# A change to a kernel

A Trainium2 kernel in raw Bass. Each change is traced through the code before it is run; then its result is given, and at the end why.

## The inputs

The reference program's inputs, by name, type and shape:

~~~text
x: float32 [64, 128, 128]
ctx_768: float32 [64, 77, 96]
L0_xattn_w_q: float32 [128, 1024]
L0_xattn_w_kv: float32 [96, 2048]
L0_xattn_w_out: float32 [1024, 128]
L0_xattn_b_out: float32 [128]
L0_ffn_router_w: float32 [8, 128]
L0_ffn_w1: float32 [8, 176, 128]
L0_ffn_w2: float32 [8, 128, 176]
L0_ffn_w3: float32 [8, 176, 128]
L0_ffn_sw1: float32 [176, 128]
L0_ffn_sw2: float32 [128, 176]
L0_ffn_sw3: float32 [176, 128]
~~~

## The kernel

This version passes the check below. Parts that the changes do not touch are left out, as marked.

~~~python
import numpy as np
import concourse.bass as bass
from concourse import mybir
from contextlib import ExitStack
NB, NQ, D = 64, 128, 128
NK, DC = 77, 96
H, DH = 16, 64
E, I, TOPK = 8, 176, 2
GB = 4
NG = NB // GB
HK = H * NK
KR = 96
FU = (E + 1) * I
FC = -(-FU // 128)
FP = FC * 128
FL = FU - (FC - 1) * 128
SP = [(0, 6), (6, 12), (12, 16)]
CP = [(0, GB), (GB, 34), (34, NB)]
OP = [(0, 6), (6, 11), (11, 16)]
GR = 16
EPS = 1e-5
VBOOST = 128.0
TINY = 2.0 ** -60
BIG = 3.0e38
def program(nc, x_d, ctx_d, wq_d, wk_d, wv_d, wo_d, bo_d, rw_d, w1_d, w3_d, w2_d, sel_d,
            ident_d, rank_d, out_d):
    F, R, HF, BF, U = (mybir.dt.float32, mybir.dt.float32r, mybir.dt.float16, mybir.dt.bfloat16,
                       mybir.dt.uint32)
    ACT, ALU, AX = mybir.ActivationFunctionType, mybir.AluOpType, mybir.AxisListType
    ds = bass.ds
    stack = ExitStack()
    with stack:
        def sb(name, shape, dt=F):
            return stack.enter_context(nc.sbuf_tensor(name, shape, dt))
        def bank(name):
            return stack.enter_context(nc.psum_tensor(name, [128, 512], F))
        def sem(name):
            return stack.enter_context(nc.semaphore(name))
        X = sb("X", [128, NB, D])
        ctx_rows = sb("ctx_raw", [128, NB * NK])
# ... lines 41 to 51 left out
        P = sb("P", [128, 2, HK])
        v_hi = sb("v_hi", [KR, 2, H, DH + 1], HF)
        v_lo = sb("v_lo", [KR, 2, H, DH + 1], HF)
        O = sb("O", [128, 2, H * DH])
        OT = sb("OT", [128, 2, 8, NQ])
# ... lines 57 to 62 left out
        ve = sb("ve", [128, 1])
        rstd = sb("rstd", [128, 2])
        half = sb("half", [128, 4])
        ident = sb("ident", [128, 128])
        w1_hi = sb("w1_hi", [128, FP], R)
        w1_lo = sb("w1_lo", [128, FP], R)
        w3_hi = sb("w3_hi", [128, FP - 128], R)
        w3_lo = sb("w3_lo", [128, FP - 128], R)
        rw = sb("rw", [128, E])
        rw_hi = sb("rw_hi", [128, E], R)
        rw_lo = sb("rw_lo", [128, E], R)
        sel = sb("sel", [128, FP], BF)
        amax = sb("amax", [128, 4])
        amall = sb("amall", [128, 4])
        sc = sb("sc", [128, 8])
        rank = sb("rank", [128, GB, E])
        gT = sb("gT", [128, 2 * GB * NQ], BF)
        NT = GB * NQ
        LAG = 3
        HS, HP = 3, LAG
        with ExitStack() as phase_a:
            def early(name, shape, dt=F):
                return phase_a.enter_context(nc.sbuf_tensor(name, shape, dt))
            G = early("G", [128, 2 * GB, H, NK])
# ... lines 87 to 98 left out
        P_flat = P[:, :, :].rearrange("p a n -> p (a n)")
        wv_raw, wo_raw = P_flat[0:DC, 0:H * DH], P_flat[:, H * DH:2 * H * DH]
        w1_raw = pt_hi[:, :, :].rearrange("p a n -> p (a n)").bitcast(F)
        w3_raw = pt_lo[:, :, :].rearrange("p a n -> p (a n)").bitcast(F)
        G_flat = G[:, :, :, :].rearrange("p b h k -> p (b h k)")
        w2_raw = hid[:, :, :].rearrange("p c n -> p (c n)")[:, 0:FP]
        x2T_hi, x2T_lo = a_hi, a_lo
        x2 = ctx_rows[:, 0:NT].rearrange("p (b n) -> p b n", b=GB)
        gate_rows = ctx_rows[:, NT:2 * NT].rearrange("p (b n) -> p b n", b=GB)
        lgT = ctx_rows[0:E, 2 * NT:3 * NT]
        small = ctx_rows[:, 3 * NT:4 * NT]
        y_T = OT[:, 1, :, :].rearrange("p c n -> p (c n)")[:, 0:NT]
        SB = [bank(f"S{p}") for p in range(3)]
        QB = [bank(f"Q{p}") for p in range(2)]
        WB = [bank(f"W{p}") for p in range(3)]
        names = ("ld_x0 ld_x1 ld_x2 ld_ctx0 ld_ctx1 ld_ctx2 ld_qk0 ld_qk1 ld_wv ld_wo ld_w1 ld_w3 ld_rw ld_id ld_sel ld_w2 ld_bo "
                 "ld_rank st_out amax_zero amax_done amax_all scale_step wv_lo_done wo_done a_mm a_hi_done a_lo_done wv_hi_done "
                 "w1_hi_done w3_hi_done w2_hi_done w2_lo_done rw_hi_done w_lo_done half_set ones_set pt_zero "
                 "s_S s_V s_G s_O s_PT s_T s_out s_xT "
                 "a_G a_Vhi a_exp a_PThi a_T a_xT a_cg a_cv "
                 "d_max d_sub d_Vlo d_rec d_On d_PTlo d_res d_bn d_aggr d_xln d_cg d_cv p_ve p_rstd p_xb "
                 "b_x2T b_lgT b_lg b_gT b_a b_b b_g b_y b_yt "
                 "c_x2hi c_lgT c_gT c_silu c_hid c_yT r_hid v_x2lo v_bn v_aggr v_x2 v_gate v_step v_gated v_hid v_out q_rstd q_ve gt_zero").split()
        s = {n: sem(n) for n in names}
        FIRST, LOOP0, LOOP1, LAST = -GB, GB, NB - 2 * GB, NB + 1
        HEAD = NB - GB
        def on(t, lo, hi):
            return not isinstance(t, int) or lo <= t < hi
        def at_slot(t, *which):
            return isinstance(t, int) and t in which
        def wait(eng, name, value):
            if not isinstance(value, int) or value > 0:
                eng.wait_ge(s[name], value)
        def apart(eng):
            eng.nop(nofuse=True)
        def buffer(c, n):
            return c % n if c < FC - 1 else n
        def past(g, c, n):
            return FC * g + (0 if c == FC - 1 else c - n + (c >= n))
        def slots(eng, slot):
            for t in range(FIRST, LOOP0):
                slot(t, t % GB)
            with eng.Fori(1, LOOP1 // GB) as g:
                for j in range(GB):
                    slot(g * GB + j, j)
            for t in range(LOOP1, LAST + 1):
                slot(t, t % GB)
        def q_bank(j, c):
            return (5 * j + (0, 1, 3, 4)[c]) % 2
        def misc(g):
            return WB[0] if isinstance(g, int) and g == 0 else QB[1]
        def up_banks(c):
            if c in (0, FC - 1):
                return SB[(2, 0)[c > 0]], SB[0]
            return (SB[0], SB[2]) if c % 2 == 0 else (SB[1], QB[0])
        def x_bank(j):
            return (5 * j + 2) % 2
        block = stack.enter_context(nc.Block())
        @block.sync
        def _(sp):
# ... lines 159 to 167 left out
            sp.dma_start(X[:, 0:GB, :], x_d[:, 0:GB, :]).then_inc(s["ld_x0"], 16)
            sp.dma_start(ident[:, :], ident_d).then_inc(s["ld_id"], 16)
            sp.dma_start(bo[:, :], bo_d).then_inc(s["ld_bo"], 16)
            sp.dma_start(rw[:, :], rw_d).then_inc(s["ld_rw"], 16)
            sp.dma_start(wo_raw, wo_d).then_inc(s["ld_wo"], 16)
            sp.dma_start(X[:, GB:2 * GB, :], x_d[:, GB:2 * GB, :]).then_inc(s["ld_x1"], 16)
            sp.dma_start(X[:, 2 * GB:, :], x_d[:, 2 * GB:, :]).then_inc(s["ld_x2"], 16)
            sp.dma_start(rank[:, :, :], rank_d).then_inc(s["ld_rank"], 16)
            sp.wait_ge(s["s_S"], 3 * HEAD)
            sp.dma_start(w2_raw, w2_d).then_inc(s["ld_w2"], 16)
            with sp.Fori(0, NG) as g:
                sp.wait_ge(s["v_out"], g + 1)
                sp.dma_start(out_d[:, ds(g * GB, GB), :], X[:, ds(g * GB, GB), :]).then_inc(s["st_out"], 16)
            sp.wait_ge(s["st_out"], 16 * NG)
        @block.gpsimd
        def _(pool):
            pool.dma_start(sel[:, :], sel_d).then_inc(s["ld_sel"], 16)
            pool.memset(half[:, :], -0.5).then_inc(s["half_set"], 1)
            pool.memset(amax[:, :], 0.0).then_inc(s["amax_zero"], 1)
            pool.memset(v_lo[:, :, :, :], 0.0).then_inc(s["ones_set"], 1)
            pool.memset(v_hi[:, :, :, :], 1.0).then_inc(s["ones_set"], 1)
            pool.wait_ge(s["amax_done"], 4)
            nc.gpsimd.partition_all_reduce(amall[:, :], amax[:, :], 128, bass.bass_isa.ReduceOp.max).then_inc(s["amax_all"], 1)
            pool.wait_ge(s["half_set"], 1)
            def spread(g):
                pool.wait_ge(s["v_aggr"], g + 1)
                apart(pool)
                pool.tensor_scalar(small[:, 12:12 + GB], small[:, 1:2 * GB:2], EPS, 1.0, ALU.add, ALU.mult).then_inc(s["q_ve"], 1)
                pool.wait_ge(s["q_ve"], g + 1)
                pool.tensor_tensor(small[:, 8:8 + GB], small[:, 12:12 + GB], half[:, :], ALU.pow).then_inc(s["q_rstd"], 1)
            def slot(t, j):
                if on(t, -2, NB - 2):
                    wait(pool, "d_aggr", t + 3)
                    apart(pool)
                    pool.tensor_scalar(ve[:, 0:1], mv[:, j % 2, 1:2], EPS, 1.0, ALU.add, ALU.mult).then_inc(s["p_ve"], 1)
                    pool.wait_ge(s["p_ve"], t + 3)
                    pool.tensor_tensor(rstd[:, j % 2:j % 2 + 1], ve[:, 0:1], half[:, 0:1], ALU.pow).then_inc(s["p_rstd"], 1)
                if at_slot(t, FIRST + 3):
                    pool.wait_ge(s["w_lo_done"], 2)
                    pool.wait_ge(s["p_rstd"], 2)
                    pool.memset(w1_raw[64:KR, :], 0.0).then_inc(s["pt_zero"], 1)
                    pool.memset(w3_raw[64:KR, :], 0.0).then_inc(s["pt_zero"], 1)
                    pool.wait_ge(s["pt_zero"], 2)
                if on(t, 1, NB + 1):
                    if isinstance(t, int):
                        pool.wait_ge(s[("ld_x0", "ld_x1", "ld_x2")[min((t - 1) // GB, 2)]], 16)
                    if at_slot(t, 1):
                        pool.wait_ge(s["ld_bo"], 16)
                    if at_slot(t, LOOP0 - 1):
                        pool.wait_ge(s["ld_x2"], 16)
                    wait(pool, "d_res", t - 2)
                    k = (j + 1) % 2
                    pool.tensor_tensor(xb[:, k:k + 1, :], X[:, ds(t - 1, 1), :], bo[:, :].rearrange("p (a n) -> p a n", a=1),
                                       ALU.add).then_inc(s["p_xb"], 1)
                if at_slot(t, HEAD):
                    spread(0)
            slots(pool, slot)
            def group(g, more):
                for c in range(FC):
                    pool.wait_ge(s["c_hid"], FC * g + c + 1)
                    k = buffer(c, HP)
                    pool.tensor_tensor(hid_lo[:, k, :], hid[:, buffer(c, HS), :], hid_hi[:, k, :].bitcast(F),
                                       ALU.subtract).then_inc(s["r_hid"], 1)
                    if more and c == 0:
                        spread(g + 1)
            group(0, True)
            with pool.Fori(1, NG - 1) as g:
                group(g, True)
            group(NG - 1, False)
        @block.scalar
        def _(act):
            for q in range(4):
                act.wait_ge(s["a_mm"], q + 1)
                act.activation(a_hi[0:DC, q * 512:(q + 1) * 512], [*SB, QB[0]][q][0:DC, :], ACT.Copy,
                               scale=DH ** -0.5).then_inc(s["a_hi_done"], 1)
            def x2_high(g):
                act.wait_ge(s["b_x2T"], g + 1)
                wait(act, "b_a", FC * (g - 1))
                apart(act)
                act.activation(x2T_hi[:, ds(g % 2 * NT, NT)], misc(g)[:, :], ACT.Copy).then_inc(s["c_x2hi"], 1)
            def logits_out(g):
                act.wait_ge(s["b_lgT"], g + 1)
                act.activation(lgT, misc(g)[0:E, :], ACT.Copy).then_inc(s["c_lgT"], 1)
            def gates_out(g):
                act.wait_ge(s["b_gT"], g + 1)
                apart(act)
                act.activation(gT[:, ds(g % 2 * NT, NT)], misc(g)[:, :], ACT.Copy).then_inc(s["c_gT"], 1)
            def slot(t, j):
                def context_high(t):
                    if isinstance(t, int):
                        act.wait_ge(s["ld_ctx0" if t == FIRST else "ld_ctx1"], 16)
                        if t == 0:
                            act.wait_ge(s["ld_ctx2"], 16)
                    wait(act, "s_G", 4 * (t + 4))
                    apart(act)
                    act.activation(cg_hi[:, :], ctx_raw[:, ds((t + 4) * NK, GB * NK)], ACT.Copy).then_inc(s["a_cg"], 1)
                if at_slot(t, FIRST):
                    context_high(t)
                if on(t, -1, NB - 1):
                    wait(act, "s_V", 2 * t)
                    apart(act)
                    act.activation(cv_hi[:, (j + 1) % 2, :], ctx_raw[:, ds((t + 1) * NK, NK)], ACT.Copy).then_inc(s["a_cv"], 1)
                def v_high(k):
                    wait(act, "s_V", 2 * t + k + 1)
                    if k == 0:
                        wait(act, "s_O", 3 * (t - 1))
                    act.activation(v_hi[0:NK, j % 2, 8 * k:8 * k + 8, 0:DH],
                                   WB[k][0:NK, :].rearrange("p (h n) -> p h n", h=8), ACT.Copy).then_inc(s["a_Vhi"], 1)
                def exps(p):
                    lo, hi = SP[p]
                    wait(act, "d_sub", 3 * t + p + 1)
                    act.activation(P[:, j % 2, lo * NK:hi * NK], P[:, j % 2, lo * NK:hi * NK], ACT.Exp).then_inc(s["a_exp"], 1)
                def g_out(k):
                    wait(act, "s_G", 4 * (t + 4) + k + 1)
                    if k == 0 and j == 0:
                        wait(act, "s_S", 3 * t)
                    half_ = (t // GB + 1) % 2 if isinstance(t, int) else ((t + 4) // GB) % 2
                    apart(act)
                    act.activation(G[:, ds(half_ * GB, GB), 4 * j + k, :],
                                   WB[(2, 0, 1, 0)[k]][:, 0:GB * NK].rearrange("p (b n) -> p b n", b=GB),
                                   ACT.Copy).then_inc(s["a_G"], 1)
                def pt_high(c):
                    wait(act, "s_PT", 4 * t + c + 1)
                    if c == 0:
                        wait(act, "s_O", 3 * (t - 1))
                        if at_slot(t, 0, 1):
                            act.wait_ge(s["pt_zero"], 2)
                    act.activation(pt_hi[0:NK, j % 2, c * 512:(c + 1) * 512], QB[q_bank(j, c)][0:NK, :],
                                   ACT.Copy).then_inc(s["a_PThi"], 1)
                def oT(k):
                    wait(act, "s_T", 2 * (t - 1) + k + 1)
                    wait(act, "s_out", t - 2)
                    act.activation(OT[:, (j + 1) % 2, 4 * k:4 * k + 4, :],
                                   WB[1 + k][:, :].rearrange("p (c n) -> p c n", c=4), ACT.Copy).then_inc(s["a_T"], 1)
                now, gon, old = on(t, 0, NB), on(t, FIRST, NB - GB), on(t, 1, NB + 1)
                if now:
# ... lines 304 to 316 left out
                if on(t, -1, NB - 1):
                    wait(act, "s_xT", t + 2)
                    wait(act, "s_S", 3 * t)
                    act.activation(xT[:, (j + 1) % 2, :], QB[x_bank(j)][:, 0:NQ], ACT.Copy).then_inc(s["a_xT"], 1)
                if gon:
                    g_out(3)
                if on(t + 1, FIRST, NB - GB) and j == GB - 1:
                    context_high(t + 1)
                if now:
                    pt_high(2); pt_high(3)
                if old:
                    oT(0); oT(1)
                if at_slot(t, HEAD + 2):
                    x2_high(0)
                if at_slot(t, HEAD + 3):
                    logits_out(0)
                if at_slot(t, HEAD + 4):
                    act.wait_ge(s["ld_w2"], 16)
                    act.wait_ge(s["s_S"], 3 * NB)
                    act.activation(w2_hi[:, :], w2_raw, ACT.Copy).then_inc(s["w2_hi_done"], 1)
                if at_slot(t, FIRST, FIRST + 1):
                    w, hi, raw = (("w1", w1_hi, w1_raw), ("w3", w3_hi, w3_raw))[t - FIRST]
                    act.wait_ge(s["ld_" + w], 16)
                    act.activation(hi[:, :], raw[:, 0:hi.shape[1]], ACT.Copy).then_inc(s[w + "_hi_done"], 1)
                if at_slot(t, FIRST + 1):
                    act.wait_ge(s["ld_rw"], 16)
                    act.activation(rw_hi[:, :], rw[:, :], ACT.Copy).then_inc(s["rw_hi_done"], 1)
                if at_slot(t, FIRST + 2):
                    act.wait_ge(s["scale_step"], 7)
                    act.wait_ge(s["ld_wv"], 16)
                    act.activation(wv_hi[:, :], wv_raw, ACT.Copy, scale=sc[0:DC, 4:5]).then_inc(s["wv_hi_done"], 1)
                    act.wait_ge(s["ld_wo"], 16)
                    act.activation(wo[:, :, :], wo_raw.rearrange("p (c n) -> p c n", c=8), ACT.Copy,
                                   scale=sc[:, 5:6]).then_inc(s["wo_done"], 1)
            slots(act, slot)
            def chunk(g, c):
                wait(act, "v_gated", FC * g + max(c - 1, 0))
                act.wait_ge(s["b_a"], FC * g + c + 1)
                act.activation(silu[:, c % 2, :], up_banks(c)[0][:, :], ACT.Silu).then_inc(s["c_silu"], 1)
            def hid_high(g, c):
                wait(act, "b_y", past(g, c, HP))
                act.wait_ge(s["v_hid"], FC * g + c + 1)
                act.activation(hid_hi[:, buffer(c, HP), :], hid[:, buffer(c, HS), :], ACT.Copy).then_inc(s["c_hid"], 1)
            def result_out(g):
                act.wait_ge(s["b_y"], FC * (g + 1))
                act.activation(y_T, WB[2][:, :], ACT.Copy).then_inc(s["c_yT"], 1)
            def group(g, more):
                for c in range(FC):
                    if c == LAG and (not isinstance(g, int) or g > 0):
                        result_out(g - 1)
                    chunk(g, c)
                    if more and c == 12:
                        gates_out(g + 1)
                    if c > 0:
                        hid_high(g, c - 1)
                    elif not isinstance(g, int) or g > 0:
                        hid_high(g - 1, FC - 1)
                    if more and c == 4:
                        x2_high(g + 1)
                    if more and c == 5:
                        logits_out(g + 1)
            gates_out(0)
            group(0, True)
            with act.Fori(1, NG - 1) as g:
                group(g, True)
            group(NG - 1, False)
            hid_high(NG - 1, FC - 1)
            result_out(NG - 1)
        @block.vector
        def _(dve):
            for q in range(4):
                dve.wait_ge(s["a_hi_done"], q + 1)
                dve.scalar_tensor_tensor(a_lo[0:DC, q * 512:(q + 1) * 512], [*SB, QB[0]][q][0:DC, :], DH ** -0.5,
                                         a_hi[0:DC, q * 512:(q + 1) * 512].bitcast(F), ALU.mult,
                                         ALU.subtract).then_inc(s["a_lo_done"], 1)
            def scales():
                dve.wait_ge(s["amax_zero"], 1)
                for k, (name, of) in enumerate((("ctx0", 0), ("wv", 3), ("ctx1", 1), ("ctx2", 2))):
                    dve.wait_ge(s["ld_" + name], 16)
                    data = wv_raw if of == 3 else ctx_raw[:, CP[of][0] * NK:CP[of][1] * NK]
                    dve.tensor_reduce(amax[0:DC, of:of + 1], data, AX.X, ALU.max,
                                      apply_absolute_value=True).then_inc(s["amax_done"], 1)
                dve.wait_ge(s["amax_all"], 1)
                dve.tensor_reduce(sc[:, 0:1], amall[:, 0:3], AX.X, ALU.max).then_inc(s["scale_step"], 1)
# ... lines 401 to 412 left out
            def step(ins, g):
                ins.then_inc(s["v_step"], 1)
                steps.append(1)
                dve.wait_ge(s["v_step"], g * STEPS + len(steps))
            STEPS = 15
            def moments(g):
                for i in range(GB):
                    dve.bn_stats(small[:, 16 + 6 * i:22 + 6 * i],
                                 X[:, ds(g * GB + i, 1), :].rearrange("p a n -> p (a n)")).then_inc(s["v_bn"], 1)
                dve.wait_ge(s["v_bn"], GB * (g + 1))
                apart(dve)
                for i in range(GB):
                    last = dve.bn_aggr(small[:, 2 * i:2 * i + 2], small[:, 16 + 6 * i:22 + 6 * i])
                last.then_inc(s["v_aggr"], 1)
            def norm(g):
                wait(dve, "b_x2T", g)
                dve.wait_ge(s["v_aggr"], g + 1)
                dve.wait_ge(s["q_rstd"], g + 1)
                for i in range(GB):
                    last = dve.tensor_scalar(x2[:, i:i + 1, :], X[:, ds(g * GB + i, 1), :], small[:, 2 * i:2 * i + 1],
                                             small[:, 8 + i:9 + i], ALU.subtract, ALU.mult)
                last.then_inc(s["v_x2"], 1)
            def x2_low(g):
                dve.wait_ge(s["c_x2hi"], g + 1)
                dve.tensor_tensor(x2T_lo[:, ds(g % 2 * NT, NT)], misc(g)[:, :], x2T_hi[:, ds(g % 2 * NT, NT)].bitcast(F),
                                  ALU.subtract).then_inc(s["v_x2lo"], 1)
            at = [64 + 32 * i for i in range(8)]
            tile = lambda n: small[:, at[n]:at[n] + GB * E].rearrange("p (b e) -> p b e", e=E)
            lg, eq, pick, pick2, rest, part = (tile(n) for n in range(6))
            bf, bf2 = (small[:, at[n]:at[n] + GB * E // 2].bitcast(BF).rearrange("p (b e) -> p b e", e=E) for n in (6, 7))
            best, best_rank = small[:, 48:48 + GB], small[:, 52:52 + GB]
            hi, mid, lo = (gate_rows[:, :, GR * n:GR * n + E] for n in range(3))
            def wide(tiles):
                return tiles.unsqueeze(2).broadcast_to([128, GB, E])
            def ties(of, g):
                step(dve.tensor_reduce(best, of, AX.X, ALU.max), g)
                step(dve.tensor_tensor(eq, of, wide(best), ALU.is_equal), g)
            def first(into, g):
                step(dve.tensor_tensor(eq, eq, rank[:, :, :], ALU.mult), g)
                step(dve.tensor_reduce(best_rank, eq, AX.X, ALU.max), g)
                step(dve.tensor_tensor(into, eq, wide(best_rank), ALU.is_equal), g)
            PARTS = 6
            def gates(g, part_):
                if part_ == 0:
                    steps.clear()
                    dve.wait_ge(s["b_lg"], g + 1)
                    step(dve.tensor_copy(lg, misc(g)[:, 0:GB * E].rearrange("p (b e) -> p b e", e=E)), g)
                    ties(lg, g)
# ... lines 461 to 476 left out
                    dve.tensor_tensor(part, pick, bf, ALU.subtract).then_inc(s["v_gate"], 1)
                    dve.tensor_copy(hi, bf).then_inc(s["v_gate"], 1)
                    dve.wait_ge(s["v_gate"], 5 * g + 2)
                    dve.tensor_copy(bf2, part).then_inc(s["v_gate"], 1)
                    dve.wait_ge(s["v_gate"], 5 * g + 3)
                    dve.tensor_tensor(lo, part, bf2, ALU.subtract).then_inc(s["v_gate"], 1)
                    dve.tensor_copy(mid, bf2).then_inc(s["v_gate"], 1)
            def slot(t, j):
                def context_low(t):
                    wait(dve, "a_cg", (t + 8) // GB)
                    dve.tensor_tensor(cg_lo[:, :], ctx_raw[:, ds((t + 4) * NK, GB * NK)], cg_hi[:, :].bitcast(F),
                                      ALU.subtract).then_inc(s["d_cg"], 1)
                if at_slot(t, FIRST):
                    context_low(t)
                def piece_max(p):
                    lo, hi = SP[p]
                    wait(dve, "s_S", 3 * t + p + 1)
                    dve.tensor_reduce(top[:, j % 2, lo:hi], SB[p][:, 0:(hi - lo) * NK].rearrange("p (h k) -> p h k", k=NK),
                                      AX.X, ALU.max).then_inc(s["d_max"], 1)
                def piece_sub(p):
                    lo, hi = SP[p]
                    wait(dve, "d_max", 3 * t + p + 1)
                    if p == 0:
                        wait(dve, "s_PT", 4 * (t - 1))
                        if at_slot(t, 0, 1):
                            dve.wait_ge(s["wv_lo_done"], 1)
                            dve.wait_ge(s["wo_done"], 1)
                    dve.tensor_tensor(P[:, j % 2, lo * NK:hi * NK].rearrange("p (h k) -> p h k", k=NK),
                                      SB[p][:, 0:(hi - lo) * NK].rearrange("p (h k) -> p h k", k=NK),
                                      top[:, j % 2, lo:hi].unsqueeze(2).broadcast_to([128, hi - lo, NK]),
                                      ALU.subtract).then_inc(s["d_sub"], 1)
                def v_low(k):
                    wait(dve, "a_Vhi", 2 * t + k + 1)
                    dve.tensor_tensor(v_lo[0:NK, j % 2, 8 * k:8 * k + 8, 0:DH],
                                      WB[k][0:NK, :].rearrange("p (h n) -> p h n", h=8),
                                      v_hi[0:NK, j % 2, 8 * k:8 * k + 8, 0:DH], ALU.subtract).then_inc(s["d_Vlo"], 1)
                def piece(p):
                    lo, hi = OP[p]
                    return SB[p][:, 0:(hi - lo) * (DH + 1)].rearrange("p (h n) -> p h n", n=DH + 1)
                def sums(p):
                    lo, hi = OP[p]
                    wait(dve, "s_O", 3 * (t - 1) + p + 1)
                    dve.reciprocal(rec[:, (j + 1) % 2, lo:hi].unsqueeze(2), piece(p)[:, :, DH:DH + 1]).then_inc(s["d_rec"], 1)
                def normed(p):
                    lo, hi = OP[p]
                    wait(dve, "d_rec", 3 * (t - 1) + p + 1)
                    wait(dve, "s_T", 2 * (t - 2))
                    dve.tensor_tensor(O[:, (j + 1) % 2, lo * DH:hi * DH].rearrange("p (h n) -> p h n", n=DH),
                                      piece(p)[:, :, 0:DH],
                                      rec[:, (j + 1) % 2, lo:hi].unsqueeze(2).broadcast_to([128, hi - lo, DH]),
                                      ALU.mult).then_inc(s["d_On"], 1)
                def pt_low(c):
                    wait(dve, "a_PThi", 4 * t + c + 1)
                    dve.tensor_tensor(pt_lo[0:NK, j % 2, c * 512:(c + 1) * 512], QB[q_bank(j, c)][0:NK, :],
                                      pt_hi[0:NK, j % 2, c * 512:(c + 1) * 512], ALU.subtract).then_inc(s["d_PTlo"], 1)
# ... lines 532 to 550 left out
                if on(t, -1, NB - 1):
                    wait(dve, "a_cv", t + 2)
                    dve.tensor_tensor(cv_lo[:, (j + 1) % 2, :], ctx_raw[:, ds((t + 1) * NK, NK)],
                                      cv_hi[:, (j + 1) % 2, :].bitcast(F), ALU.subtract).then_inc(s["d_cv"], 1)
                if on(t, -2, NB - 2):
                    if isinstance(t, int):
                        dve.wait_ge(s[("ld_x0", "ld_x1", "ld_x2")[min((t + 2) // GB, 2)]], 16)
                    if at_slot(t, LOOP0 - 1):
                        dve.wait_ge(s["ld_x2"], 16)
                    dve.bn_stats(bn[:, :], X[:, ds(t + 2, 1), :].rearrange("p a n -> p (a n)")).then_inc(s["d_bn"], 1)
                    dve.wait_ge(s["d_bn"], t + 3)
                    apart(dve)
# ... lines 563 to 565 left out
                if at_slot(t, HEAD):
                    dve.memset(gate_rows[:, :, :], 0.0).then_inc(s["gt_zero"], 1)
                    moments(0)
                    dve.wait_ge(s["gt_zero"], 1)
                    dve.memset(gate_rows[:, :, E:E + 1], 1.0).then_inc(s["gt_zero"], 1)
                if at_slot(t, HEAD + 1):
                    norm(0)
                if on(t, 0, NB):
                    pt_low(2); pt_low(3)
                if at_slot(t, HEAD + 2):
                    x2_low(0)
                if at_slot(t, HEAD + 4):
                    dve.wait_ge(s["ld_rank"], 16)
                    for part_ in range(PARTS - 1):
                        gates(0, part_)
                if at_slot(t, FIRST):
                    scales()
                if at_slot(t, FIRST + 1, FIRST + 2):
                    w, hi, lo, raw = (("w1", w1_hi, w1_lo, w1_raw), ("w3", w3_hi, w3_lo, w3_raw))[t - FIRST - 1]
                    dve.wait_ge(s[w + "_hi_done"], 1)
                    dve.tensor_tensor(lo[:, :], raw[:, 0:hi.shape[1]], hi[:, :].bitcast(F), ALU.subtract).then_inc(s["w_lo_done"], 1)
                if at_slot(t, FIRST + 2):
                    dve.wait_ge(s["rw_hi_done"], 1)
                    dve.tensor_tensor(rw_lo[:, :], rw[:, :], rw_hi[:, :].bitcast(F), ALU.subtract).then_inc(s["w_lo_done"], 1)
                    dve.wait_ge(s["wv_hi_done"], 1)
                    dve.scalar_tensor_tensor(wv_lo[:, :], wv_raw, sc[0:DC, 4:5], wv_hi[:, :].bitcast(F), ALU.mult,
                                             ALU.subtract).then_inc(s["wv_lo_done"], 1)
            slots(dve, slot)
            def chunk(g, c, more):
                wait(dve, "r_hid", past(g, c, HS))
                if c == 0:
                    wait(dve, "v_hid", FC * g)
                dve.wait_ge(s["b_g"], FC * g + c + 1)
                dve.wait_ge(s["c_silu"], FC * g + c + 1)
                dve.tensor_tensor(gated[:, c % 2, :], WB[c % 2][:, :], silu[:, c % 2, :], ALU.mult).then_inc(s["v_gated"], 1)
                if more and c >= FC - 1 - PARTS and c < FC - 1:
                    gates(g + 1, c - (FC - 1 - PARTS))
                if c < FC - 1:
                    dve.wait_ge(s["b_b"], (FC - 1) * g + c + 1)
                dve.wait_ge(s["v_gated"], FC * g + c + 1)
                if c < FC - 1:
                    out, up, gate = hid[:, buffer(c, HS), :], up_banks(c)[1][:, :], gated[:, c % 2, :]
                else:
                    out, up, gate = hid[0:64, HS, :], up_banks(c)[1][64:128, :], gated[0:64, c % 2, :]
                dve.tensor_tensor(out, up, gate, ALU.mult).then_inc(s["v_hid"], 1)
            def group(g, more):
                for c in range(FC):
                    chunk(g, c, more)
                    if more and c == 0:
                        moments(g + 1)
                    if more and c == 2:
                        norm(g + 1)
                    if c == LAG and (not isinstance(g, int) or g > 0):
                        result(g - 1)
                    if more and c == 4:
                        x2_low(g + 1)
            def result(g):
                dve.wait_ge(s["b_yt"], g + 1)
                dve.tensor_tensor(X[:, ds(g * GB, GB), :], QB[1][:, :].rearrange("p (b n) -> p b n", b=GB),
                                  X[:, ds(g * GB, GB), :], ALU.add).then_inc(s["v_out"], 1)
            gates(0, PARTS - 1)
            dve.wait_ge(s["w2_hi_done"], 1)
            dve.wait_ge(s["s_O"], 3 * NB)
            dve.tensor_tensor(w2_lo[:, :], w2_raw, w2_hi[:, :].bitcast(F), ALU.subtract).then_inc(s["w2_lo_done"], 1)
            dve.wait_ge(s["w2_lo_done"], 1)
            dve.memset(hid[64:128, HS, :], 0.0)
            group(0, True)
# ... lines 633 to 637 left out
        def _(pe):
            for q in range(4):
                pe.wait_ge(s["ld_qk0" if q == 0 else "ld_qk1"], 32)
                for i in range(4):
                    h = 4 * q + i
                    last = pe.matmul([*SB, QB[0]][q][0:DC, i * D:(i + 1) * D], wk_raw[:, h * DC:(h + 1) * DC],
                                     wq_raw[:, h * D:(h + 1) * D], start=True, stop=True)
                last.then_inc(s["a_mm"], 1)
            pe.wait_ge(s["a_lo_done"], 4)
            def three(out, w_hi, w_lo, m_hi, m_lo):
                pe.matmul(out, w_hi, m_hi, start=True, stop=False)
                pe.matmul(out, w_hi, m_lo, start=False, stop=False)
                return pe.matmul(out, w_lo, m_hi, start=False, stop=True)
            def x2_turn(g):
                pe.wait_ge(s["v_x2"], g + 1)
                wait(pe, "v_out", g - 1)
                for i in range(GB):
                    last = pe.transpose(misc(g)[:, i * NQ:(i + 1) * NQ], x2[:, i, :], ident[:, :])
                last.then_inc(s["b_x2T"], 1)
            def logits(g):
                pe.wait_ge(s["v_x2lo"], g + 1)
                at = ds(g % 2 * NT, NT)
                three(misc(g)[0:E, :], rw_hi[:, :], rw_lo[:, :], x2T_hi[:, at], x2T_lo[:, at]).then_inc(s["b_lgT"], 1)
            def logits_turn(g):
                pe.wait_ge(s["c_lgT"], g + 1)
                apart(pe)
                for i in range(GB):
                    last = pe.transpose(misc(g)[:, i * E:(i + 1) * E], lgT[:, i * NQ:(i + 1) * NQ], ident[0:E, 0:E])
                last.then_inc(s["b_lg"], 1)
            def gates_turn(g):
                pe.wait_ge(s["v_gate"], 5 * g + 5)
                for i in range(GB):
                    last = pe.transpose(misc(g)[:, i * NQ:(i + 1) * NQ], gate_rows[:, i, :], ident[:, :])
                last.then_inc(s["b_gT"], 1)
            def slot(t, j):
                def scores():
                    wait(pe, "a_xT", t + 1)
                    wait(pe, "a_G", 4 * (t - j) + 16)
                    half_ = (t // GB) % 2 if isinstance(t, int) else (t // GB) % 2
                    for p, (lo, hi) in enumerate(SP):
                        wait(pe, "d_On", 3 * (t - 2) + p + 1)
                        pe.matmul(SB[p][:, 0:(hi - lo) * NK], xT[:, j % 2, :],
                                  G_flat[:, ds((half_ * GB + j) * HK + lo * NK, (hi - lo) * NK)],
                                  start=True, stop=True).then_inc(s["s_S"], 1)
                def values(k):
                    wait(pe, "d_cv", t + 1)
                    if k == 0 and at_slot(t, HEAD + 3):
                        pe.wait_ge(s["v_x2lo"], 1)
                    if k == 0:
                        wait(pe, "a_G", 4 * (t + 4) if on(t, FIRST, NB - GB) else 4 * (NB - GB))
                    else:
                        wait(pe, "a_T", 2 * (t - 2) + 1)
                    if at_slot(t, 0):
                        pe.wait_ge(s["wv_lo_done"], 1)
                        pe.wait_ge(s["a_G"], 16)
                    cols = slice(k * 512, (k + 1) * 512)
                    three(WB[k][0:NK, :], cv_hi[:, j % 2, :], cv_lo[:, j % 2, :], wv_hi[:, cols],
                          wv_lo[:, cols]).then_inc(s["s_V"], 1)
# ... lines 696 to 708 left out
                def pv(p):
# ... lines 710 to 715 left out
                    if p == 0:
                        wait(pe, "d_PTlo", 4 * t)
                        wait(pe, "d_Vlo", 2 * t)
                        if at_slot(t, 1):
                            pe.wait_ge(s["ones_set"], 2)
                    for i, h in enumerate(range(lo, hi)):
                        out = SB[p][:, i * (DH + 1):(i + 1) * (DH + 1)]
# ... lines 723 to 727 left out
                def p_turn(c):
                    wait(pe, "a_exp", 3 * t + (1, 2, 2, 3)[c])
                    if c < 3:
                        wait(pe, "d_PTlo", 4 * t + (-1, 0, 2)[c])
                    elif on(t, -1, NB - 1):
                        wait(pe, "a_xT", t + 2)
                    else:
                        wait(pe, "d_PTlo", 4 * t + 1)
                    for i in range(4):
                        h = 4 * c + i
                        last = pe.transpose(QB[q_bank(j, c)][0:NK, i * NQ:(i + 1) * NQ],
                                            P[:, j % 2, h * NK:(h + 1) * NK], ident[:, :])
                    last.then_inc(s["s_PT"], 1)
                def o_turn(k):
                    wait(pe, "d_On", 3 * (t - 1) + k + 2)
                    if k == 0:
                        if on(t, FIRST, NB - GB):
                            wait(pe, "a_G", 4 * (t + 4) + 3)
                        elif on(t, 0, NB):
                            wait(pe, "d_Vlo", 2 * t + 2)
                        else:
                            wait(pe, "a_T", 2 * (t - 2) + 1)
                    else:
                        wait(pe, "d_res", t - 1)
                    for i in range(4):
                        c = 4 * k + i
                        last = pe.transpose(WB[1 + k][:, i * NQ:(i + 1) * NQ], O[:, (j + 1) % 2, c * 128:(c + 1) * 128], ident[:, :])
                    last.then_inc(s["s_T"], 1)
                def project():
                    wait(pe, "a_T", 2 * (t - 1))
                    if on(t, FIRST, NB - GB):
                        wait(pe, "a_G", 4 * (t + 4) + 1)
                    if at_slot(t, 2):
                        pe.wait_ge(s["wo_done"], 1)
                    for c in range(8):
                        last = pe.matmul(WB[2][:, 0:D], OT[:, j % 2, c, :], wo[:, c, :], start=(c == 0), stop=(c == 7))
                    last.then_inc(s["s_out"], 1)
                now, gon, old = on(t, 0, NB), on(t, FIRST, NB - GB), on(t, 1, NB + 1)
                if now:
# ... lines 767 to 781 left out
                if on(t, -1, NB - 1):
                    wait(pe, "d_xln", t + 2)
                    if at_slot(t, -1):
                        pe.wait_ge(s["ld_id"], 16)
                    wait(pe, "d_PTlo", 4 * t + 1)
                    pe.transpose(QB[x_bank(j)][:, 0:NQ], xln[:, (j + 1) % 2, :], ident[:, :]).then_inc(s["s_xT"], 1)
                if gon:
                    g_piece(3)
                if now:
                    p_turn(2); p_turn(3)
                if old:
                    o_turn(0); o_turn(1)
                if at_slot(t, HEAD + 2, HEAD + 3):
                    pe.wait_ge(s["d_Vlo"], 2 * t + 1)
                    (x2_turn, logits)[t - HEAD - 2](0)
                if at_slot(t, HEAD + 4):
                    logits_turn(0)
            slots(pe, slot)
            def up(g, c):
                at, cols = ds(g % 2 * NT, NT), slice(c * 128, (c + 1) * 128)
                before = FC * g + max(c - 1, 0)
                last = c == FC - 1
                if c in (0, 2):
                    wait(pe, "v_hid", FC * g + c - (2 if c == 0 else 1))
                else:
                    wait(pe, "c_silu", before)
                three(up_banks(c)[0][:, :], w1_hi[:, cols], w1_lo[:, cols], x2T_hi[:, at], x2T_lo[:, at]).then_inc(s["b_a"], 1)
                if c == 0:
                    pe.wait_ge(s["c_gT"], g + 1)
                wait(pe, "v_gated", before)
                pe.matmul(WB[c % 2][:, :], sel[:, cols], gT[:, at], start=True, stop=True).then_inc(s["b_g"], 1)
                if last:
                    return
                wait(pe, "v_hid", before)
                three(up_banks(c)[1][:, :], w3_hi[:, cols], w3_lo[:, cols], x2T_hi[:, at], x2T_lo[:, at]).then_inc(s["b_b"], 1)
            def down(g, c):
                if c == 0:
                    wait(pe, "c_yT", g)
                pe.wait_ge(s["r_hid"], FC * g + c + 1)
                k, cols, first, final = buffer(c, HP), slice(c * 128, (c + 1) * 128), c == 0, c == FC - 1
                pe.matmul(WB[2][:, :], w2_hi[:, cols], hid_hi[:, k, :], start=first, stop=False)
                pe.matmul(WB[2][:, :], w2_hi[:, cols], hid_lo[:, k, :], start=False, stop=False)
                pe.matmul(WB[2][:, :], w2_lo[:, cols], hid_hi[:, k, :], start=False, stop=final).then_inc(s["b_y"], 1)
            def result_turn(g):
                pe.wait_ge(s["c_yT"], g + 1)
                for i in range(GB):
                    last = pe.transpose(QB[1][:, i * NQ:(i + 1) * NQ], y_T[:, i * D:(i + 1) * D], ident[:, :])
                last.then_inc(s["b_yt"], 1)
            def group(g, more):
                for c in range(FC):
                    up(g, c)
                    if more and c == 12:
                        gates_turn(g + 1)
                    if c >= LAG:
                        down(g, c - LAG)
                    elif not isinstance(g, int) or g > 0:
                        down(g - 1, FC - LAG + c)
                    if c == LAG and (not isinstance(g, int) or g > 0):
                        result_turn(g - 1)
                    if more and c == 4:
                        x2_turn(g + 1)
                    if more and c == 5:
                        logits(g + 1)
                    if more and c == 6:
                        logits_turn(g + 1)
            pe.wait_ge(s["w_lo_done"], 3)
            pe.wait_ge(s["ld_sel"], 16)
            pe.wait_ge(s["d_PTlo"], 4 * NB)
            pe.wait_ge(s["a_T"], 2 * NB)
            pe.wait_ge(s["d_On"], 3 * NB)
            pe.wait_ge(s["d_res"], NB)
            gates_turn(0)
            pe.wait_ge(s["w2_lo_done"], 1)
            group(0, True)
            with pe.Fori(1, NG - 1) as g:
# ... lines 857 to 861 left out
def kernel(x, ctx_768, L0_xattn_w_q, L0_xattn_w_kv, L0_xattn_w_out, L0_xattn_b_out, L0_ffn_router_w,
# ... lines 863 to 896 left out
    ins = [nc.dram_tensor(n + "_in", a.shape, mybir.dt.from_np(a.dtype), kind="ExternalInput").ap() for n, a in arrays.items()]
    out = nc.dram_tensor("y_out", (128, NB, D), mybir.dt.float32, kind="ExternalOutput").ap()
# ... lines 899 to 902 left out
~~~

## The check

Each version is built for the chip and then run in the instruction-level simulator with its race detector on. The run must end, and the outputs must be finite and agree with the reference within bounds. A version can fail by a data race, a semaphore race, a deadlock, NaN or inf, wrong values, a read of memory that it has not written, or a refusal by the build. The simulator fills memory that was never written with NaN and refuses most reads of bytes that still belong to an earlier tile.

## Change 1, to the kernel above

~~~diff
--- before.py
+++ after.py
@@ -69,8 +69,6 @@
         w3_hi = sb("w3_hi", [128, FP - 128], R)
         w3_lo = sb("w3_lo", [128, FP - 128], R)
         rw = sb("rw", [128, E])
-        rw_hi = sb("rw_hi", [128, E], R)
-        rw_lo = sb("rw_lo", [128, E], R)
         sel = sb("sel", [128, FP], BF)
         amax = sb("amax", [128, 4])
         amall = sb("amall", [128, 4])
@@ -105,7 +103,7 @@
         x2T_hi, x2T_lo = a_hi, a_lo
         x2 = ctx_rows[:, 0:NT].rearrange("p (b n) -> p b n", b=GB)
         gate_rows = ctx_rows[:, NT:2 * NT].rearrange("p (b n) -> p b n", b=GB)
-        lgT = ctx_rows[0:E, 2 * NT:3 * NT]
+        x2T = ctx_rows[:, 2 * NT:3 * NT]
         small = ctx_rows[:, 3 * NT:4 * NT]
         y_T = OT[:, 1, :, :].rearrange("p c n -> p (c n)")[:, 0:NT]
         SB = [bank(f"S{p}") for p in range(3)]
@@ -113,12 +111,12 @@
         WB = [bank(f"W{p}") for p in range(3)]
         names = ("ld_x0 ld_x1 ld_x2 ld_ctx0 ld_ctx1 ld_ctx2 ld_qk0 ld_qk1 ld_wv ld_wo ld_w1 ld_w3 ld_rw ld_id ld_sel ld_w2 ld_bo "
                  "ld_rank st_out amax_zero amax_done amax_all scale_step wv_lo_done wo_done a_mm a_hi_done a_lo_done wv_hi_done "
-                 "w1_hi_done w3_hi_done w2_hi_done w2_lo_done rw_hi_done w_lo_done half_set ones_set pt_zero "
+                 "w1_hi_done w3_hi_done w2_hi_done w2_lo_done w_lo_done half_set ones_set pt_zero "
                  "s_S s_V s_G s_O s_PT s_T s_out s_xT "
                  "a_G a_Vhi a_exp a_PThi a_T a_xT a_cg a_cv "
                  "d_max d_sub d_Vlo d_rec d_On d_PTlo d_res d_bn d_aggr d_xln d_cg d_cv p_ve p_rstd p_xb "
-                 "b_x2T b_lgT b_lg b_gT b_a b_b b_g b_y b_yt "
-                 "c_x2hi c_lgT c_gT c_silu c_hid c_yT r_hid v_x2lo v_bn v_aggr v_x2 v_gate v_step v_gated v_hid v_out q_rstd q_ve gt_zero").split()
+                 "b_x2T b_lg b_gT b_a b_b b_g b_y b_yt "
+                 "c_x2hi c_x2T c_gT c_silu c_hid c_yT r_hid v_x2lo v_bn v_aggr v_x2 v_gate v_step v_gated v_hid v_out q_rstd q_ve gt_zero").split()
         s = {n: sem(n) for n in names}
         FIRST, LOOP0, LOOP1, LAST = -GB, GB, NB - 2 * GB, NB + 1
         HEAD = NB - GB
@@ -245,9 +243,8 @@
                 wait(act, "b_a", FC * (g - 1))
                 apart(act)
                 act.activation(x2T_hi[:, ds(g % 2 * NT, NT)], misc(g)[:, :], ACT.Copy).then_inc(s["c_x2hi"], 1)
-            def logits_out(g):
-                act.wait_ge(s["b_lgT"], g + 1)
-                act.activation(lgT, misc(g)[0:E, :], ACT.Copy).then_inc(s["c_lgT"], 1)
+                wait(act, "b_lg", g)
+                act.activation(x2T, misc(g)[:, :], ACT.Copy).then_inc(s["c_x2T"], 1)
             def gates_out(g):
                 act.wait_ge(s["b_gT"], g + 1)
                 apart(act)
@@ -328,8 +325,6 @@
                     oT(0); oT(1)
                 if at_slot(t, HEAD + 2):
                     x2_high(0)
-                if at_slot(t, HEAD + 3):
-                    logits_out(0)
                 if at_slot(t, HEAD + 4):
                     act.wait_ge(s["ld_w2"], 16)
                     act.wait_ge(s["s_S"], 3 * NB)
@@ -338,9 +333,6 @@
                     w, hi, raw = (("w1", w1_hi, w1_raw), ("w3", w3_hi, w3_raw))[t - FIRST]
                     act.wait_ge(s["ld_" + w], 16)
                     act.activation(hi[:, :], raw[:, 0:hi.shape[1]], ACT.Copy).then_inc(s[w + "_hi_done"], 1)
-                if at_slot(t, FIRST + 1):
-                    act.wait_ge(s["ld_rw"], 16)
-                    act.activation(rw_hi[:, :], rw[:, :], ACT.Copy).then_inc(s["rw_hi_done"], 1)
                 if at_slot(t, FIRST + 2):
                     act.wait_ge(s["scale_step"], 7)
                     act.wait_ge(s["ld_wv"], 16)
@@ -373,8 +365,6 @@
                         hid_high(g - 1, FC - 1)
                     if more and c == 4:
                         x2_high(g + 1)
-                    if more and c == 5:
-                        logits_out(g + 1)
             gates_out(0)
             group(0, True)
             with act.Fori(1, NG - 1) as g:
@@ -585,8 +575,6 @@
                     dve.wait_ge(s[w + "_hi_done"], 1)
                     dve.tensor_tensor(lo[:, :], raw[:, 0:hi.shape[1]], hi[:, :].bitcast(F), ALU.subtract).then_inc(s["w_lo_done"], 1)
                 if at_slot(t, FIRST + 2):
-                    dve.wait_ge(s["rw_hi_done"], 1)
-                    dve.tensor_tensor(rw_lo[:, :], rw[:, :], rw_hi[:, :].bitcast(F), ALU.subtract).then_inc(s["w_lo_done"], 1)
                     dve.wait_ge(s["wv_hi_done"], 1)
                     dve.scalar_tensor_tensor(wv_lo[:, :], wv_raw, sc[0:DC, 4:5], wv_hi[:, :].bitcast(F), ALU.mult,
                                              ALU.subtract).then_inc(s["wv_lo_done"], 1)
@@ -656,13 +644,10 @@
                 last.then_inc(s["b_x2T"], 1)
             def logits(g):
                 pe.wait_ge(s["v_x2lo"], g + 1)
-                at = ds(g % 2 * NT, NT)
-                three(misc(g)[0:E, :], rw_hi[:, :], rw_lo[:, :], x2T_hi[:, at], x2T_lo[:, at]).then_inc(s["b_lgT"], 1)
-            def logits_turn(g):
-                pe.wait_ge(s["c_lgT"], g + 1)
-                apart(pe)
+                pe.wait_ge(s["c_x2T"], g + 1)
                 for i in range(GB):
-                    last = pe.transpose(misc(g)[:, i * E:(i + 1) * E], lgT[:, i * NQ:(i + 1) * NQ], ident[0:E, 0:E])
+                    last = pe.matmul(misc(g)[:, i * E:(i + 1) * E], x2T[:, i * NQ:(i + 1) * NQ], rw[:, :],
+                                     start=True, stop=True)
                 last.then_inc(s["b_lg"], 1)
             def gates_turn(g):
                 pe.wait_ge(s["v_gate"], 5 * g + 5)
@@ -683,6 +668,7 @@
                     wait(pe, "d_cv", t + 1)
                     if k == 0 and at_slot(t, HEAD + 3):
                         pe.wait_ge(s["v_x2lo"], 1)
+                        pe.wait_ge(s["c_x2T"], 1)
                     if k == 0:
                         wait(pe, "a_G", 4 * (t + 4) if on(t, FIRST, NB - GB) else 4 * (NB - GB))
                     else:
@@ -791,11 +777,11 @@
                     p_turn(2); p_turn(3)
                 if old:
                     o_turn(0); o_turn(1)
+                if at_slot(t, HEAD + 3):
+                    pe.wait_ge(s["ld_rw"], 16)
                 if at_slot(t, HEAD + 2, HEAD + 3):
                     pe.wait_ge(s["d_Vlo"], 2 * t + 1)
                     (x2_turn, logits)[t - HEAD - 2](0)
-                if at_slot(t, HEAD + 4):
-                    logits_turn(0)
             slots(pe, slot)
             def up(g, c):
                 at, cols = ds(g % 2 * NT, NT), slice(c * 128, (c + 1) * 128)
@@ -842,9 +828,7 @@
                         x2_turn(g + 1)
                     if more and c == 5:
                         logits(g + 1)
-                    if more and c == 6:
-                        logits_turn(g + 1)
-            pe.wait_ge(s["w_lo_done"], 3)
+            pe.wait_ge(s["w_lo_done"], 2)
             pe.wait_ge(s["ld_sel"], 16)
             pe.wait_ge(s["d_PTlo"], 4 * NB)
             pe.wait_ge(s["a_T"], 2 * NB)
~~~

### Trace

1. Hunks, in order.
- SBUF: `rw_hi` and `rw_lo` ([128, 8], R) go.
- Views: `lgT` (partitions 0:8, columns 1024:1536 of `ctx_rows`) becomes `x2T`, the same columns on 128 partitions.
- Semaphores: `rw_hi_done`, `b_lgT`, `c_lgT` go; `c_x2T` comes.
- Scalar: `x2_high` gains `wait(act, "b_lg", g)` and a second copy, `misc(g)` to `x2T`. `logits_out`, its two calls and the `rw_hi` copy go.
- Vector: the `rw_lo` subtract and its `w_lo_done` increment go.
- PE: `logits` becomes four fp32 matmuls into `misc(g)[:, i*E:(i+1)*E]`. `logits_turn` and its calls go. `values(0)` at HEAD+3 gains a `c_x2T` wait, HEAD+3 gains an `ld_rw` wait, and `w_lo_done` drops from 3 to 2.

2. Constants. NT = 512, FU = 1584, FC = 13, HEAD = 60, LAST = 65, NG = 16. `misc(0)` is WB[0]. `misc(g)` for g of 1 or more, and for a loop variable, is QB[1].

3. `w_lo_done`. The remaining increments are w1_lo at slot -3 and w3_lo at slot -2, a total of 2. The pool wait of 2 precedes its memsets of `w1_raw` and `w3_raw`, and previously could be met only by these same first two in vector order. The PE wait of 2 is reachable.

4. Shapes and dtypes. A matmul computes lhsT.T @ rhs. `x2T[:, i*128:(i+1)*128]` is [D=128, NQ=128] and `rw` is [128, 8], giving [NQ, 8] at columns 8i..8i+7. The vector engine reads `misc(g)[:, 0:GB * E]` as (b e), so columns 0..31 match in order. The old path ended in the same layout through [8, 128] transposes. Both operands are F, so no R operand is mixed in. The output is 32 bytes per partition inside one bank.

5. Do four `start=True` matmuls in one bank spoil each other? By the Trainium skill's PSUM page, a first matmul clears has_written bits over the bank but not data. Each of the four is a complete group (`stop=True`), so nothing accumulates later and the columns are disjoint. Closed.

6. First contents of `rw`. The sync queue issues `sp.dma_start(rw[:, :], rw_d)` with +16 on `ld_rw`. The only PE reader is `logits`, first met at slot 63 after `pe.wait_ge(s["ld_rw"], 16)`. Later groups follow in PE order. No other printed line writes `rw`.

7. Is the wider `x2T` region free? Columns 1024:1536 hold context tiles 13 to 19. `cv_hi` and `cv_lo` read tile t+1, so these end by slot 18, and the `cg` reads end earlier still. The write occurs at slot 62, after `b_x2T` >= 1. PE raised that after `v_x2`, which the vector engine raised in slot 61 after its own `cv_lo` reads. Late reads (tile 63, columns 4851:4928) do not overlap. `x2` is 0:512, `gate_rows` 512:1024, `small` 1536:2048. All are disjoint, and `x2` and `small` already use all partitions.

8. First trip. Slot 62, PE: `x2_turn(0)` waits `d_Vlo` 125, then writes WB[0] and raises `b_x2T` to 1. Scalar: `x2_high(0)` copies to `x2T_hi` (`c_x2hi` = 1). `b_lg` with value 0 emits no wait, then the copy to `x2T` gives `c_x2T` = 1. Vector: `x2_low(0)` gives `v_x2lo` = 1.
Slot 63, PE: `values(0)` overwrites WB[0]. Could it destroy the transpose before the second scalar copy? The new `pe.wait_ge(s["c_x2T"], 1)` stands before it, beside `v_x2lo`.

9. Does that wait form a cycle? Scalar reaches the copy after `oT(0); oT(1)` of slot 62, which need `s_T` from PE's slot 62. PE raised these before `x2_turn(0)`. Nothing there needs PE's slot 63.

10. End of slot 63: `logits(0)` waits `d_Vlo` 127, that is `v_low(0)` of slot 63, itself behind `a_Vhi`. So both readers of WB[0] are finished. The matmuls write columns 0:32 and raise `b_lg` to 1. In slot 64 `values` is off, and `o_turn` uses WB[1] and WB[2]. `gates(0, 0)` waits `b_lg` >= 1 and reads. `gates_turn(0)` overwrites WB[0] only after `v_gate` >= 5, downstream of that read.

11. Second trip, group(0). At c = 4 PE runs `x2_turn(1)` on QB[1]. Scalar runs `x2_high(1)`: `b_x2T` >= 2, hi copy, `b_lg` >= 1 (already met at slot 63), copy to `x2T`, `c_x2T` = 2. Vector gives `v_x2lo` = 2. PE at c = 5 waits both and writes `b_lg` = 2. Vector part 0 of the gates runs at c = 6, waiting `b_lg` >= 2.

12. Middle trip, g = 7, next group 8. The `x2T` write waits `b_lg` >= 8, so group 7's matmul reads have ended. `x2_turn(8)` waits `v_out` >= 7, given by `result(6)` at c = 3. PE's `logits(8)` waits `v_x2lo` >= 9 and `c_x2T` >= 9. The last call is from g = 14, for group 15, needing `b_lg` >= 15, supplied by group 13's trip. Group 15 has `more` False. No value is short.

13. What went with `logits_turn`? Its `c_lgT` wait held PE back until scalar had read the logits from PSUM. That intermediate no longer exists. The `apart(pe)` nop had no increment or wait. `logits` now has two waits before a statically addressed matmul; `c_x2T` orders the data it reads.

14. Both readers of `misc(g)`. Scalar raises `c_x2hi` and starts the second copy. The vector engine waits only for `c_x2hi` before `x2_low(g)` reads the same bank. Do these reads overlap? Yes: nothing orders the second scalar copy against the vector read, on WB[0] for g = 0 and QB[1] afterwards.
The skill's PSUM page says different engines on one bank and quadrant collide on the chip, reads against reads included. So this is a real hardware hazard.

15. Would the check stop there? Neither access writes the bank, so the bytes read cannot depend on their order. The destinations, `x2T` and `x2T_lo`, are separate. The next writer, `values(0)` in slot 63 for g = 0 and `logits` afterwards, waits for both `v_x2lo` and `c_x2T`. The listed failure is two unordered accesses, a bank conflict among them, but nothing printed says whether the detector counts a pair of reads. The other hi/low pairs, such as `v_high` and `v_low`, are ordered by data and give no evidence either way. This stays an open risk.

16. Accuracy. The old three-term split approximated the fp32 product; plain fp32 operands drop no low part. The transposed `x2` and the copy stay fp32. Top-2 selection should not move beyond the bounds.

17. `c_x2T` and `b_lg` each rise from one engine in program order, with no clear. Gate lines partly left out are untouched by the diff.

18. Forecast. Data order, counts, shapes and first writes all close. The riskiest new access is the second scalar read of `misc(g)` beside `x2_low`; against writers it is closed by `pe.wait_ge(s["c_x2T"], g + 1)` and the wait in `values`. If anything fails, it should be a bank conflict from that pair of reads. A pass is more likely.

Verdict before the run: it passes the check (chance of passing: 64 in 100).

### Result

The version failed with a data race.

~~~text
PsumBankConflict: PSUM bank conflict (core 0): DVE READ(W0) and the earlier Activation READ(W0) both use PSUM bank 5, partitions 0-31, and nothing orders them: the earlier instruction is Activation instruction #1101 and engine DVE is only synchronized with Activation instructions through #1100.
Prior Instruction I-1442 : ACT Activation out=[dt.float32@ctx_raw_set+1024:[[4928, 128], [1, 512]]] in=[dt.float32@W0_set:[[512, 128], [1, 512]], 0, 1, 0] func=ActivationFunctionType.Copy  update:S[c_x2T]++1
Current Instruction I-2855 : DVE TensorTensor wait:S[c_x2hi]>=1 out=[dt.float32r@a_lo_set:[[2048, 128], [1, 512]]] in=[dt.float32@W0_set:[[512, 128], [1, 512]], dt.float32@a_hi_set:[[2048, 128], [1, 512]]] op=AluOpType.subtract  update:S[v_x2lo]++1
~~~

## Trying a fix

Step 14 found this: Activation #1101 is the second copy in `x2_high(0)`, and `x2_low(0)` waits only for `c_x2hi`, hence DVE synchronized through #1100 on W0, bank 5. A repair can hold the DVE read until `c_x2T`; later groups have the same gap on QB[1].

~~~diff
--- before.py
+++ after.py
@@ -424,5 +424,5 @@
                 last.then_inc(s["v_x2"], 1)
             def x2_low(g):
-                dve.wait_ge(s["c_x2hi"], g + 1)
+                dve.wait_ge(s["c_x2T"], g + 1)
                 dve.tensor_tensor(x2T_lo[:, ds(g % 2 * NT, NT)], misc(g)[:, :], x2T_hi[:, ds(g % 2 * NT, NT)].bitcast(F),
                                   ALU.subtract).then_inc(s["v_x2lo"], 1)
~~~

`c_x2T` reaches g + 1 only after both Activation reads of `misc(g)`, so one changed line orders the pair in every group and still covers the write of `x2T_hi`. No cycle appears: the second copy waits for `b_lg` at g, which rests on `x2_low(g - 1)`, never on `x2_low(g)`. `c_x2hi` now has no waiter. The remaining risk is a fault hidden behind the first message, such as in the four new matmuls. Chance of passing: 87 in 100.

The patched version passed the check.

The run confirms that holding the Vector read until `c_x2T` clears the message, and the check found no second fault behind it; the patched version was not run on a chip. The patch cures the fault, since the chip would get the same order. That `c_x2hi` has no waiter left is known for the printed lines only. Filling `x2T` before `x2T_hi`, with `x2_low` still behind `c_x2hi`, is another place, not tried.

## Why change 1 failed

The rule comes from the Trainium skill's PSUM page and the message: two engines may not use one bank and quadrant at once, reads included. Before the change, Scalar's first read was covered by `c_x2hi`, and its later read in `logits_out` waited for `b_lgT`, which PE raised only after `v_x2lo`.

A chip would be exposed too. The page measured Scalar reads against Vector reads raising `PSUM_COLLISION`, mostly with wrong data. This kernel on a chip: not run.

The trace in hindsight. The forecast was wrong. Step 14 found the exact pair and stated the rule, "reads against reads included". Step 15 then set it aside: "the bytes read cannot depend on their order", and "nothing printed says whether the detector counts a pair of reads".

The first holds only for reads that come one after the other. Nothing keeps these two apart in time, and by the PSUM page simultaneous readers mostly get wrong data. The second is true of the printed check, but it was no ground for favouring a pass. Step 15 itself counts "a bank conflict among them" under the listed failure, and two unordered reads of one bank and quadrant by different engines fit that page's rule.

Step 15 is right that `v_high` and `v_low` are ordered by data and so do not settle the question.

Step 18 ranked a pass above a pair that step 14 had already shown unordered in every group. Steps 9 and 12 hold, and the patched version rests on them: the copy that raises `c_x2T` is reached without help from the Vector read that now waits for it.

To carry over. When a change adds a second PSUM read after the increment that releases another engine's read of the same bank and quadrant, treat the two reads as a conflict unless something orders them. Checking only against writers is not enough for PSUM.
